# A change to a kernel

A Trainium2 kernel in raw Bass. Each change is traced through the code before it is run; then its result is given, and at the end why.

## The inputs

The reference program's inputs, by name, type and shape:

~~~text
x: float32 [10000, 512]
src: int32 [2500]
dst: int32 [2500]
edge_attr_8: float32 [2500, 8]
edge_weight: float32 [2500]
node_vec: float32 [10000]
L0_gnn_ln_g: float32 [512]
L0_gnn_ln_b: float32 [512]
L0_gnn_Wq: float32 [512, 512]
L0_gnn_bq: float32 [512]
L0_gnn_Wk: float32 [512, 512]
L0_gnn_bk: float32 [512]
L0_gnn_Wv: float32 [512, 512]
L0_gnn_bv: float32 [512]
L0_gnn_W1: float32 [512, 512]
L0_gnn_b1: float32 [512]
L0_gnn_W2: float32 [512, 512]
L0_gnn_b2: float32 [512]
L0_ffn_Wr: float32 [512, 4]
L0_ffn_br: float32 [4]
L0_ffn_Wgate: float32 [4, 512, 4]
L0_ffn_bgate: float32 [4, 4]
L0_ffn_W1: float32 [16, 512, 32]
L0_ffn_W3: float32 [16, 512, 32]
L0_ffn_W2: float32 [16, 32, 512]
L1_gnn_W0_1: float32 [512, 512]
L1_gnn_W1_1: float32 [512, 512]
L1_gnn_b1: float32 [512]
L1_gnn_W0_2: float32 [512, 512]
L1_gnn_W1_2: float32 [512, 512]
L1_gnn_b2: float32 [512]
L1_ffn_router_w: float32 [512, 8]
L1_ffn_w1: float32 [8, 512, 32]
L1_ffn_b1: float32 [8, 32]
L1_ffn_w2: float32 [8, 32, 512]
L1_ffn_b2: float32 [8, 512]
L1_ffn_gamma: float32 [8, 512]
L1_ffn_beta: float32 [8, 512]
~~~

## The kernel

This version passes the check below. Parts that the changes do not touch are left out, as marked.

~~~python
from contextlib import ExitStack
import concourse.bass as bass
from concourse import mybir
F32 = mybir.dt.float32
F32R = mybir.dt.float32r
BF16 = mybir.dt.bfloat16
I32 = mybir.dt.int32
ALU = mybir.AluOpType
ACT = mybir.ActivationFunctionType
X_AXIS = mybir.AxisListType.X
P = 128
D = 512
KC = D // P
N = 10000
NG = 20
T = 4
GR = T * P
# ... lines 18 to 23 left out
ET = 20
EG = ET // T
EP = ET * P
HEADS = 8
HD = D // HEADS
# ... lines 29 to 36 left out
LOGITS = 2 * EXPERTS1
# ... lines 38 to 53 left out
class Steps:
    def __init__(self, eng, sem, base=0):
        self.eng, self.sem, self.base, self.n = eng, sem, base, 0
    def __call__(self, ins):
        ins.then_inc(self.sem, 1)
        self.n += 1
        return ins
    def settle(self):
        self.eng.wait_ge(self.sem, self.base + self.n)
    def link(self, ins):
        self(ins)
        self.settle()
# ... lines 66 to 70 left out
    def sb(self, name, shape, dt=F32):
        return self.stack.enter_context(self.nc.sbuf_tensor(f"{self.tag}_{name}", shape, dt, side=self.side))
    def ps(self, name):
        return self.stack.enter_context(self.nc.psum_tensor(f"{self.tag}_{name}", [P, D], F32))
    def sem(self, name):
        self.sems.append(self.nc.alloc_semaphore(name=f"{self.tag}_{name}"))
        return self.sems[-1]
# ... lines 78 to 84 left out
class Ranking:
# ... lines 86 to 105 left out
        for half in range(2):
# ... lines 107 to 111 left out
    def compare_act(self, act_, x, t):
        n = 2 * self.made_before(x, t, "act")
        for half in range(2):
            if n + half:
                act_.wait_ge(self.compared["act"], n + half)
            act_.activation(self.junk["act"], self.row[x][:, half * HALF:half * HALF + HALF].bitcast(F32), ACT.Sign,
                            bias=self.key[x][:, t:t + 1].bitcast(F32), scale=-1.0,
                            accum_out=self.count[x][:, t, half:half + 1]).then_inc(self.compared["act"], 1)
# ... lines 120 to 139 left out
class Softmax:
# ... lines 141 to 173 left out
    def part(self, v, g, n):
# ... lines 175 to 180 left out
        elif n < 3:
            half = slice((n - 1) * GR // 2, n * GR // 2)
# ... lines 183 to 200 left out
class Early:
    def __init__(self, c):
        self.x = [c.sb(f"x{n}", [P, T, D]) for n in range(2)]
        self.wr, self.wr_in = c.sb("wr", [P, KC, P], F32R), c.sb("wr_in", [P, KC, SETS * 4])
# ... lines 205 to 211 stand in the diff
            [c.sem(f"weight_{n}{i}") for i in range(4)] for n in ("in", "high", "low"))
    STATS = 2 * T + 2
    def norm(self, act_, n):
        act_.wait_ge(self.shifted, 2 * n + 2)
        for t in range(T):
            act_.activation(self.x[n][:, t, :], self.x[n][:, t, :], ACT.Identity, bias=self.shift[n][:, t:t + 1],
                            scale=self.gain[n][:, t:t + 1]).then_inc(self.normed, 1)
def attention_phase(nc, a, k, keep, hi, lo):
    with ExitStack() as stack:
# ... lines 221 to 226 left out
        with ExitStack() as inner:
            cr = Core(nc, inner, "rank", side="right")
            r = Ranking(cr, {e: value[:, n, late:late + HALF // 2].bitcast(BF16) for n, e in enumerate(("dve", "act"))})
            r.w12_out = cr.sem("w12_out")
# ... lines 231 to 241 left out
        early = Early(Core(nc, keep, "early", side="right"))
# ... lines 243 to 250 left out
def sort_sources(nc, a, k, r, hi, lo, bias, headsel, headsel2):
    with ExitStack() as stack:
# ... lines 253 to 265 left out
        w12 = stage[0]
# ... lines 267 to 278 left out
        hi_made, split_done = c.sem("hi_made"), c.sem("split_done")
        block = stack.enter_context(nc.Block())
        @block.sync
        def _(sp):
# ... lines 283 to 297 left out
            sp.dma_start(k.rec_s[EP:EP + 1, :], no_slot[0:1, 0:REC_S]).then_inc(stored, 16)
# ... lines 299 to 309 stand in the diff
            pool.iota(numbers[:], pattern=[[2, EP]], base=KEY_BASE + 1, channel_multiplier=0).then_inc(numbered, 1)
            pool.iota(own_numbers[:], pattern=[[2 * P, ET]], base=KEY_BASE, channel_multiplier=2).then_inc(numbered, 1)
            m = Steps(pool, rec_made)
# ... lines 313 to 315 left out
            pool.iota(empty_row[:], pattern=[[0, NT]], base=EP, channel_multiplier=1).then_inc(tails_made, 1)
# ... lines 317 to 323 left out
            s = Steps(pool, made)
# ... lines 325 to 340 left out
            s.link(pool.affine_select(out=k.ident[:], in_=k.ident[:], compare_op=ALU.not_equal, fill=1.0,
                                      base=0, pattern=[[-1, P]], channel_multiplier=1))
            s.link(pool.affine_select(out=headsel[:], in_=headsel[:], compare_op=ALU.is_ge, fill=0.0, base=0,
                                      pattern=[[P, KC], [-HD, HEADS]], channel_multiplier=1))
            s.link(pool.affine_select(out=headsel[:], in_=headsel[:], compare_op=ALU.is_ge, fill=0.0, base=HD - 1,
                                      pattern=[[-P, KC], [HD, HEADS]], channel_multiplier=-1))
            s.link(pool.affine_select(out=headsel2, in_=headsel2, compare_op=ALU.is_ge, fill=0.0, base=0,
                                      pattern=[[1, D]], channel_multiplier=-HD))
            s.link(pool.affine_select(out=headsel2, in_=headsel2, compare_op=ALU.is_ge, fill=0.0,
                                      base=HD - 1, pattern=[[-1, D]], channel_multiplier=HD))
# ... lines 351 to 428 left out
def project_edges(nc, a, k, stack, r, hi, lo, bias, headsel, headsel2, soft, spreads, value):
# ... lines 430 to 432 left out
    st = {x: c.sb(f"st_{x}", [P, T, 6]) for x in "sd"}
    mv = {x: c.sb(f"mv_{x}", [P, T, 2]) for x in "sd"}
    ve = {x: c.sb(f"ve_{x}", [P, T]) for x in "sd"}
    r1 = {x: c.sb(f"r1_{x}", [P, T]) for x in "sd"}
    r2 = {x: c.sb(f"r2_{x}", [P, T]) for x in "sd"}
    shift = {x: c.sb(f"shift_{x}", [P, T]) for x in "sd"}
# ... lines 439 to 444 left out
    w12 = rows["s"]
# ... lines 446 to 454 left out
    stats = {x: c.sem(f"stats_{x}") for x in "sd"}
    pow_done = {x: c.sem(f"pow_done_{x}") for x in "sd"}
    normed = {x: c.sem(f"normed_{x}") for x in "sd"}
    turned = {x: c.sem(f"turned_{x}") for x in "sd"}
    hi_made = {x: c.sem(f"hi_made_{x}") for x in "sd"}
# ... lines 460 to 464 left out
        c.sem(n) for n in ("diagonal_made", "diagonal_summed", "flags_ready"))
    slots_out, slots_in = c.sem("slots_out"), c.sem("slots_in")
    repeats_made, repeated, spreads_made, attr_wide = (
        c.sem(n) for n in ("repeats_made", "repeated", "spreads_made", "attr_wide"))
# ... lines 469 to 472 left out
    by_dve, by_act = ([t for t in range(ET) if r.maker[t] == e] for e in ("dve", "act"))
# ... lines 474 to 490 left out
    def _(pool):
# ... lines 492 to 495 left out
        def power(g, x, n):
            pool.wait_ge(stats[x], NST * g + (4 if n == 0 else 7))
            pool.tensor_tensor((r1, r2)[n][x][:], ve[x][:], k.half_neg[:, 0:T], ALU.pow).then_inc(pow_done[x], 1)
# ... lines 499 to 537 left out
    def statistics(v, g, x, first=0):
        s = Steps(v, stats[x], NST * g)
        s.link(statistics0(v, g, x, range(first, T)))
        for t in range(T):
            ins = v.bn_aggr(mv[x][:, t, :], st[x][:, t, :])
            if t == T - 1:
                s.link(ins)
        var, mean = mv[x][:, :, 1], mv[x][:, :, 0]
        s(v.tensor_scalar(shift[x][:], mean, -1.0, None, ALU.mult))
        s(v.tensor_scalar(ve[x][:], var, 1e-5, None, ALU.add))
        return s
# ... lines 549 to 561 left out
    def split_lo(v, g, x, t):
        v.wait_ge(hi_made[x], 4 * g + t + 1)
        v.tensor_tensor(xl[x][:, :, t * P:t * P + P], bank(g, x, t)[:].rearrange("p (c n) -> p c n", n=P),
                        xh[x][:, :, t * P:t * P + P].bitcast(F32), ALU.subtract).then_inc(lo_made[x], 1)
    @block.vector
    def _(v):
# ... lines 568 to 582 left out
        def compare(g, n):
            if g < 3:
                for t in by_dve[3 * g + n:3 * g + n + 1]:
                    r.compare_dve(v, "d", t)
# ... lines 587 to 605 left out
        for cc in range(KC):
# ... lines 607 to 622 left out
        for g in range(EG):
# ... lines 624 to 635 left out
            for cc in range(KC):
# ... lines 637 to 642 left out
                if not last and cc == 0:
                    s = statistics(v, g + 1, "s")
                if not last and cc == 1:
                    statistics2(v, g + 1, "s", s)
                if not last and cc == 2:
# ... lines 648 to 667 stand in the diff
                if g:
# ... lines 669 to 674 stand in the diff
                    number_ranks(range(10, ET))
        v.wait_ge(score_out, EG + 1)
# ... lines 677 to 680 left out
        def w12_split(cc):
            v.wait_ge(w12_high, cc + 1)
            v.tensor_tensor(lo["wq"][:, cc, :], w12[:, cc, :], hi["wq"][:, cc, :].bitcast(F32), ALU.subtract)\
             .then_inc(w12_low, 1)
        w12_split(0)
        w12_split(1)
        for part in range(4):
            soft.part(v, EG - 1, part)
        w12_split(2)
        w12_split(3)
# ... lines 691 to 693 left out
    def norm(act_, g, x, t):
        if t == 0:
            act_.wait_ge(stats[x], NST * g + NST)
        act_.activation(rows[x][:, t, :], rows[x][:, t, :], ACT.Identity, bias=shift[x][:, t:t + 1],
                        scale=r2[x][:, t:t + 1]).then_inc(normed[x], 1)
    def split_hi(act_, g, x, t):
        act_.wait_ge(turned[x], 4 * g + t + 1 + 4)
        act_.activation(xh[x][:, :, t * P:t * P + P], bank(g, x, t)[:].rearrange("p (c n) -> p c n", n=P),
                        ACT.Copy).then_inc(hi_made[x], 1)
    @block.scalar
    def _(act_):
        def copy_flags(x, i):
# ... lines 706 to 711 stand in the diff
        act_.sem_inc(v_out, 4)
        for t in range(T):
            norm(act_, 0, "s", t)
        for t in range(T):
            split_hi(act_, 0, "s", t)
        for t in range(T):
            norm(act_, 0, "d", t)
        for g in range(EG):
# ... lines 720 to 734 left out
            act_.wait_ge(score_out, g + 1)
            act_.activation(soft.score[:], p_attr[:], ACT.Copy).then_inc(attr_out, 1)
# ... lines 737 to 744 stand in the diff
            for cc in range(KC):
                if not last:
                    split_hi(act_, g + 1, "s", cc)
                if g in flagged and cc == 1:
                    copy_flags(flagged[g], EG - 1)
# ... lines 750 to 765 stand in the diff
        for kc in range(KC):
            last = pe.transpose(bank(g, x, t)[:, kc * P:kc * P + P], rows[x][:, t, kc * P:kc * P + P], k.ident[:])
# ... lines 768 to 774 left out
    def _(pe):
# ... lines 776 to 786 left out
        pe.sem_inc(attr_turned, 1)
        pe.sem_inc(score_done, 2)
        pe.sem_inc(turned["s"], 4)
        pe.sem_inc(turned["d"], 4)
# ... lines 791 to 841 left out
def aggregate_values(nc, a, k, stack, hi, lo, early, soft, spreads, value):
# ... lines 843 to 846 left out
    w12 = hi["wq"], lo["wq"]
# ... lines 848 to 851 left out
    spread, weighted, summed, hi_made, lo_made = (c.sem(n) for n in ("spread", "weighted", "summed", "hi_made", "lo_made"))
# ... lines 853 to 856 left out
    def _(v):
# ... lines 858 to 865 left out
        def low(g, cc):
            v.wait_ge(hi_made, 4 * g + cc + 1)
            v.tensor_tensor(al[g % 2][:, cc, :], value[:, cc, g * GR + 1:g * GR + GR + 1], ah[g % 2][:, cc, :].bitcast(F32),
                            ALU.subtract).then_inc(lo_made, 1)
        statistic = Steps(v, early.stats)
        def statistics(n, part):
            if part < 2:
                v.wait_ge(early.x_in[n], 16)
                for t in range(2 * part, 2 * part + 2):
                    statistic(v.bn_stats(early.st[n][:, t, :], early.x[n][:, t, :]))
                return
            statistic.settle()
            for t in range(T):
                statistic(v.bn_aggr(early.mv[n][:, t, :], early.st[n][:, t, :]))
            statistic.settle()
            statistic(v.tensor_scalar(early.shift[n][:], early.mv[n][:, :, 0], -1.0, None, ALU.mult))
            statistic(v.tensor_scalar(early.ve[n][:], early.mv[n][:, :, 1], 1e-5, None, ALU.add))
            assert statistic.n == early.STATS * (n + 1)
        def scales(n):
            v.wait_ge(early.pow_done, n + 1)
            v.tensor_scalar(early.gain[n][:], early.rs[n][:], 1.0, None, ALU.add).then_inc(early.shifted, 1)
            v.tensor_tensor(early.shift[n][:], early.shift[n][:], early.rs[n][:], ALU.mult).then_inc(early.shifted, 1)
        scan(0, 0)
        for cc in range(1, KC):
# ... lines 890 to 892 left out
        for g in range(EG):
            for t in range(T):
# ... lines 895 to 901 left out
                if g == EG - 1:
                    if t < 2:
                        statistics(0, t)
                    if t == 1:
                        statistics(0, 2)
                    if t >= 2:
                        statistics(1, t - 2)
                    if t == 2:
                        scales(0)
# ... lines 911 to 917 stand in the diff
            for cc in range(KC):
# ... lines 919 to 921 left out
                act_.activation(ah[g % 2][:, cc, :], value[:, cc, g * GR + 1:g * GR + GR + 1], ACT.Copy).then_inc(hi_made, 1)
            for n, source, high, _, _ in coming[g - 1:g] if g else ():
                act_.wait_ge(early.weight_in[n], 16)
                for part in range(KC):
                    act_.activation(high[:, part, :], source[:, part, :], ACT.Copy).then_inc(early.weight_high[n], 1)
        early.norm(act_, 0)
    @block.gpsimd
    def _(pool):
        for n, source, high, low_, _ in coming:
            for part in range(KC):
# ... lines 932 to 940 stand in the diff
            pool.wait_ge(stored[n], 16 + 16 * ET // 2)
# ... lines 942 to 947 stand in the diff
            n, at = 4 * g + cc, slice(g * GR, g * GR + GR)
# ... lines 949 to 953 left out
        def product(g, t):
            pe.wait_ge(row_out, 4 * g + t + 1)
            for cc in range(KC):
# ... lines 957 to 959 left out
                last = split3(pe, po[t % 2][:], (ah[g % 2][:, cc, sl], al[g % 2][:, cc, sl]),
                              (w12[0][:, cc, :], w12[1][:, cc, :]), cc == 0, cc == KC - 1)
            last.then_inc(row_done, 1)
        for cc in range(KC):
# ... lines 964 to 970 left out
    def _(sp):
        for n in range(2):
            sp.sem_inc(stored[n], 16)
        sp.sem_inc(row_out, 2)
        sp.dma_start(k.values[EP:EP + P, :], k.b12[:]).then_inc(empty_rows, 16)
        for n, source, _, _, name in coming:
            sp.dma_start(source, chunks(a[name])).then_inc(early.weight_in[n], 16)
# ... lines 978 to 987 left out
def chunks(source):
    return source.rearrange("(c p) n -> p c n", p=P)
def dense0_phase(nc, a, k, hi, lo, early):
    with ExitStack() as stack:
# ... lines 992 to 996 left out
        val, val_in = early.val, early.val_in
        xf = c.sb("xf", [P, T, D])
        xh, xl = ([c.sb(f"{n}{i}", [P, KC, GR], F32R) for i in range(2)] for n in ("xh", "xl"))
        logit_t = c.sb("logit_t", [2 * SETS * 4, GR])
# ... lines 1001 to 1013 stand in the diff
        expert = c.sb("expert", [P, D])
# ... lines 1015 to 1029 left out
        consts, router_made, expert_made, routed_in = (c.sem(n) for n in ("consts", "router_made", "expert_made", "routed_in"))
# ... lines 1031 to 1033 left out
        means_made, squares_made = c.sem("means_made"), c.sem("squares_made")
        stats = [c.sem(f"stats{n}") for n in range(3)]
        shift_made = [c.sem(f"shift_made{n}") for n in range(2)]
        dev_made = c.sem("dev_made")
        pow_done = [c.sem(f"pow_done{n}") for n in range(3)]
        x0_normed = early.normed
        x1_made, x1_normed, x2_made, y_made = (c.sem(n) for n in ("x1_made", "x1_normed", "x2_made", "y_made"))
# ... lines 1041 to 1047 left out
        NSTAT, NROUTE = 4, 25
# ... lines 1049 to 1054 left out
        def _(sp):
            sp.sem_inc(y_out[0], 16)
            sp.sem_inc(y_out[1], 16)
            sp.dma_start(rbias[:], a["e_br"].broadcast_to([P, SETS * 4])).then_inc(routed_in, 16)
# ... lines 1059 to 1070 left out
            sp.dma_start(w2_stage, chunks(a["e_w2"])).then_inc(w2_in, 16)
# ... lines 1072 to 1078 left out
            sp.wait_ge(slots_in, 16)
            for n in range(2):
# ... lines 1081 to 1094 stand in the diff
                    s.link(pool.affine_select(out=m[:], in_=m[:], compare_op=ALU.is_ge, fill=0.0,
                                              base=HID1 - 1 - off, pattern=[[-1, D]], channel_multiplier=HID1))
            def power(g, n):
                pool.wait_ge(stats[n], NSTAT * g + 4 if n < 2 else 2 * g + 1)
                pool.tensor_tensor(rs[n][:], ve[n][:], k.half_neg[:, 0:T], ALU.pow).then_inc(pow_done[n], 1)
            def gather(g, t):
                pool.wait_ge(x1_made, 4 * g + t + 1)
                gather_values(pool, k, early, g, t)
            def body(i, c_):
                g = i * XS + c_
                if in_range(i, c_, 1) and g:
                    power(g + 1, 1)
                if in_range(i, c_, 2):
                    power(g + 2, 0)
                if in_range(i, c_, -1):
                    power(g - 1, 2)
# ... lines 1111 to 1113 left out
                if g < ET // 2:
                    for t in range(2 * g, 2 * g + 2):
# ... lines 1116 to 1126 stand in the diff
                gather(2, t)
            pool.iota(own_place[:], pattern=[[P, ET]], base=0, channel_multiplier=1).then_inc(place_made, 1)
            pool.wait_ge(place_made, 1)
            bodies(pool, body)
            power(NG - 1, 2)
        def statistics(v, g, u, n, first=0):
            s = Steps(v, stats[n], NSTAT * g)
            for t in range(first, tiles(g)):
                ins = v.bn_stats(st[n][:, t, :], x[u][:, t, :])
            s.link(ins)
            hold(v)
            for t in range(tiles(g)):
                ins = v.bn_aggr(mv[n][:, t, :], st[n][:, t, :])
            s.link(ins)
            s(v.tensor_scalar(shift[n][:], mv[n][:, :, 0], -1.0, None, ALU.mult))
            s(v.tensor_scalar(ve[n][:], mv[n][:, :, 1], 1e-5, None, ALU.add))
        @block.vector
        def _(v):
            v.sem_inc(hidden, 2)
            v.sem_inc(x2_made, 2)
            v.sem_inc(hl_made, 2)
            def constants():
                v.memset(wr[:, :, 2 * SETS * 4:P].bitcast(F32), 0.0).then_inc(router_made, 1)
# ... lines 1150 to 1156 stand in the diff
                if in_range(i, c_, -1):
                    v.wait_ge(x0_normed, 4 * g)
                hold(v)
                for t in range(2):
                    v.bn_stats(st[0][:, t, :], x[c_ % XS][:, t, :])
            def front0(i, c_, whole=True):
                if whole:
                    front0_begin(i, c_)
                statistics(v, i * XS + c_, c_ % XS, 0, 2)
            def front0_end(g):
                v.wait_ge(pow_done[0], g + 1)
                v.tensor_scalar(gain[:], rs[0][:], 1.0, None, ALU.add).then_inc(shift_made[0], 1)
                v.tensor_tensor(shift[0][:], shift[0][:], rs[0][:], ALU.mult).then_inc(shift_made[0], 1)
            def front1_begin(i, c_):
                g = i * XS + c_
                v.wait_ge(x1_made, 4 * g + tiles(g) + 4)
# ... lines 1173 to 1177 left out
            def front1(i, c_):
                statistics(v, i * XS + c_, c_ % XS, 1, 2)
            def front1_end(g):
                v.wait_ge(pow_done[1], g + 1)
                v.tensor_tensor(shift[1][:], shift[1][:], rs[1][:], ALU.mult).then_inc(shift_made[1], 1)
# ... lines 1183 to 1202 left out
            def add(g, u, t):
                v.wait_ge(x0_normed, 4 * g + t + 1)
                v.wait_ge(val_in[t], 16 * g + 16)
                v.tensor_tensor(x[u][:, t, :], x[u][:, t, :], val[:, t, :], ALU.add).then_inc(x1_made, 1)
# ... lines 1207 to 1239 left out
            def routing(g, between):
                s = Steps(v, route, NROUTE * g)
                def link(ins):
                    s.link(ins)
                    if s.n in between:
                        between[s.n]()
                        s.settle()
# ... lines 1247 to 1284 left out
            def body(i, c_):
                g, u, u2, n1 = i * XS + c_, c_ % XS, (c_ + 2) % XS, (c_ + 1) % 2
# ... lines 1287 to 1294 stand in the diff
                    low(g + 1, n1, 0)
                low_hidden(g, 0)
                if front:
# ... lines 1298 to 1300 left out
                if front:
# ... lines 1302 to 1305 left out
                if behind:
                    back_variance(i, c_ - 1)
                if front:
                    front0_end(g + 2)
                low_hidden(g, 1)
                if behind:
# ... lines 1312 to 1318 left out
                if front:
                    for t in range(tiles(g + 2)):
                        add(g + 2, u2, t)
                    front1_begin(i, c_ + 2)
                scale_gate(g, 3)
# ... lines 1324 to 1329 stand in the diff
                back(g, u, 2)
# ... lines 1331 to 1357 stand in the diff
            bodies(v, body)
# ... lines 1359 to 1363 left out
        def _(act_):
            def norm0(g, u, t):
                if t == 0:
                    act_.wait_ge(shift_made[0], 2 * g + 2)
                act_.activation(x[u][:, t, :], x[u][:, t, :], ACT.Identity, bias=shift[0][:, t:t + 1],
                                scale=gain[:, t:t + 1]).then_inc(x0_normed, 1)
            def norm1(g, u):
                act_.wait_ge(shift_made[1], g + 1)
                for t in range(tiles(g)):
                    act_.wait_ge(turned, 4 * g + t + 1)
                    act_.activation(xf[:, t, :], x[u][:, t, :], ACT.Identity, bias=shift[1][:, t:t + 1],
                                    scale=rs[1][:, t:t + 1]).then_inc(x1_normed, 1)
# ... lines 1376 to 1400 left out
            def squares(i, c_, ts=range(T)):
# ... lines 1402 to 1405 left out
                for t in ts:
                    act_.activation(squared[:, t, :], x[u][:, t, :], ACT.Square, bias=less_mean[:, t:t + 1],
                                    accum_out=square_sum[:, t:t + 1]).then_inc(squares_made, 1)
            def finish(g, u, t):
                if t == 0:
                    act_.wait_ge(stats[2], 2 * g + 2)
                act_.wait_ge(y_out[t % 2], 32 * g + 16 * (t // 2) + 16)
                act_.activation(y[:, t % 2, :], x[u][:, t, :], ACT.Identity, bias=shift[2][:, t:t + 1],
                                scale=rs[2][:, t:t + 1]).then_inc(y_made, 1)
            def body(i, c_):
                g, n1 = i * XS + c_, (c_ + 1) % 2
                u, u1, u2 = (c_ - 1) % XS, (c_ + 1) % XS, (c_ + 2) % XS
                front, mid, behind = in_range(i, c_, 2), in_range(i, c_, 1), in_range(i, c_, -1)
# ... lines 1419 to 1435 left out
                if behind:
                    finish(g - 1, u, 0)
                if front:
# ... lines 1439 to 1443 left out
                if front:
# ... lines 1445 to 1448 left out
                if behind:
                    finish(g - 1, u, 1)
# ... lines 1451 to 1465 stand in the diff
            act_.activation(w["w2"][0][:], w2_stage, ACT.Copy).then_inc(w2_high, 1)
            bodies(act_, body)
            squares(0, NG - 1, range(tiles(NG - 1)))
            for t in range(tiles(NG - 1)):
                finish(NG - 1, (NG - 1) % XS, t)
        @block.tensor
        def _(pe):
            pe.sem_inc(turned, 4)
            pe.sem_inc(down_done, 4)
            pe.sem_inc(mix_turned, 1)
# ... lines 1476 to 1594 left out
def messages(nc, k, tag, source, weight, jobs, table, beside, empty_rows=False):
    with ExitStack() as stack:
# ... lines 1597 to 1606 left out
        scaled, turned, summed, hi_made, lo_made, done, row_out = (
# ... lines 1608 to 1751 left out
def conv_phase(nc, a, k, prep, w11):
    with ExitStack() as stack:
# ... lines 1754 to 1758 left out
        consts, w12_in, w12_high, w12_low = (c.sem(n) for n in ("consts", "w12_in", "w12_high", "w12_low"))
# ... lines 1760 to 1784 left out
        added = c.sem("added")
# ... lines 1786 to 1856 left out
        def _(v):
# ... lines 1858 to 1898 left out
            for n in range(2):
                half = slice(2 * n, 2 * n + 2)
# ... lines 1901 to 1991 left out
def expert_weights(nc, a, k, c, ci, x):
# ... lines 1993 to 2000 left out
    x.square = c.sb("square", [P, EXPERTS1])
# ... lines 2002 to 2018 left out
    arrived, chain, consts, turned, gram_done, square_done, zeroed = (
        ci.sem(n) for n in ("arrived", "chain", "consts", "turned", "gram_done", "square_done", "zeroed"))
# ... lines 2021 to 2041 left out
    def constants(pool):
# ... lines 2043 to 2046 left out
        def band(m, base, pattern, mult, width):
            s.link(pool.affine_select(out=m, in_=m, compare_op=ALU.is_ge, fill=0.0, base=base,
                                      pattern=pattern, channel_multiplier=mult))
            s.link(pool.affine_select(out=m, in_=m, compare_op=ALU.is_ge, fill=0.0, base=width - 1 - base,
                                      pattern=[[-q, n] for q, n in pattern], channel_multiplier=-mult))
# ... lines 2052 to 2056 left out
        s(pool.affine_select(out=x.earlier[:], in_=x.earlier[:], compare_op=ALU.is_gt, fill=0.0, base=0,
                             pattern=[[1, EXPERTS1], [-1, EXPERTS1]], channel_multiplier=0))
# ... lines 2059 to 2090 left out
        elif n in (3, 4):
# ... lines 2092 to 2097 left out
        elif n in (5, 6):
# ... lines 2099 to 2101 left out
        elif n in (7, 8):
# ... lines 2103 to 2158 left out
        elif n in (13, 14):
# ... lines 2160 to 2196 left out
def dense1_phase(nc, a, k, ex, out):
    with ExitStack() as stack:
# ... lines 2199 to 2207 left out
        own_sum, less_mean, square_sum, ve, rs, spread_sq = (
            c.sb(n, [P, T]) for n in ("own_sum", "less_mean", "square_sum", "ve", "rs", "spread_sq"))
        pair = [c.sb(f"pair{n}", [P, T, 2]) for n in range(XS)]
        base = [c.sb(f"base{n}", [P, T, LOGITS]) for n in range(2)]
# ... lines 2212 to 2218 left out
        msq, var2, rs2 = c.sb("msq", [P, T]), c.sb("var2", [P, T, 2]), c.sb("rs2", [P, T, 2])
# ... lines 2220 to 2224 left out
        coef_t = c.sb("coef_t", [P, GR], F32R)
        pu, pq = ([c.ps(f"{n}{i}") for i in range(2)] for n in ("pu", "pq"))
# ... lines 2227 to 2233 stand in the diff
        relu_done, gains, affine, summed = (c.sem(n) for n in ("relu_done", "gains", "affine", "summed"))
        means, squares_made, stats, pow_done, shifted, normed = (
            c.sem(n) for n in ("means", "squares_made", "stats", "pow_done", "shifted", "normed"))
# ... lines 2237 to 2254 left out
        def later(i, c_):
            return in_range(i, c_, -1)
# ... lines 2257 to 2285 left out
        def _(pool):
# ... lines 2287 to 2294 left out
            def power(g):
                pool.wait_ge(stats, g + 1)
                pool.tensor_tensor(rs[:], ve[:], k.half_neg[:, 0:T], ALU.pow).then_inc(pow_done, 1)
            def power2(g):
                pool.wait_ge(vars_, NVAR * g + NVAR)
                pool.tensor_tensor(rs2[:].rearrange("p t n -> p (t n)"), var2[:].rearrange("p t n -> p (t n)"),
                                   k.half_neg[:, 0:T * 2], ALU.pow).then_inc(pow2_done, 1)
            def body(i, c_):
# ... lines 2303 to 2305 left out
                if in_range(i, c_, 2):
                    power(g + 2)
# ... lines 2308 to 2311 left out
            power(0)
            gather(0, 2)
            power(1)
            bodies(pool, body)
        @block.scalar
        def _(act_):
# ... lines 2318 to 2325 stand in the diff
                g, u = i * XS + c_, c_ % XS
                act_.wait_ge(y_in[u][t], i * 16 + 16 * (c_ // XS + 1))
                if t == 0:
                    act_.wait_ge(gains, g + 1)
                act_.activation(x3[u][:, t, :], x3[u][:, t, :], ACT.Copy, scale=gain[:, t:t + 1]).then_inc(affine, 1)
# ... lines 2331 to 2341 stand in the diff
                g, u = i * XS + c_, c_ % XS
                if t == 0:
                    act_.wait_ge(shifted, NSHIFT * g + 2)
                if later(i, c_):
                    act_.wait_ge(turned, 4 * g - 4 + t + 1)
                act_.activation(xf[:, t, :], x3[u][:, t, :], ACT.Identity, bias=pair[u][:, t, 1:2],
                                scale=pair[u][:, t, 0:1]).then_inc(normed, 1)
# ... lines 2349 to 2367 left out
            def body(i, c_):
                g, n, n1 = i * XS + c_, c_ % 2, (c_ + 1) % 2
                front, mid, main, behind = (in_range(i, c_, ahead) for ahead in (2, 1, 0, -1))
# ... lines 2371 to 2401 left out
                if front:
# ... lines 2403 to 2405 left out
                    square(i, c_ + 2, 1)
                if mid and tiles(g + 1) == T:
                    high(g + 1, n1, 3)
                if behind:
                    weighted_high(g - 1, 1)
                if front:
                    square(i, c_ + 2, 2)
                    if tiles(g + 2) == T:
                        square(i, c_ + 2, 3)
                if mid:
                    small_copy(g + 1)
                elif main:
                    small_copy(g + 1)
                if in_range(i, c_, 3):
                    for t in range(tiles(g + 3)):
                        half(i, c_ + 3, t)
# ... lines 2422 to 2431 stand in the diff
                high(0, 0, t - 1)
            high(0, 0, T - 1)
            for t in range(T):
                half(0, 1, t)
            small_copy(0)
            for t in range(T):
                square(0, 1, t)
            for t in range(T):
                half(0, 2, t)
            bodies(act_, body)
        @block.vector
        def _(v):
            v.sem_inc(mul_done, 16)
            v.memset(parts[:, :, 3 * TERMS:P].bitcast(F32), 0.0).then_inc(consts, 1)
            v.memset(terms[:, :, TERMS - 1:TERMS], 1.0).then_inc(consts, 1)
            for n in range(2):
                v.memset(base[n][:, :, 0:EXPERTS1], 0.0).then_inc(consts, 1)
                v.memset(place[:, n, :], float(n)).then_inc(consts, 1)
            v.wait_ge(consts, 6)
# ... lines 2451 to 2458 left out
            def mean_of(i, c_):
                g = i * XS + c_
                v.wait_ge(relu_done, 4 * g + tiles(g))
                if later(i, c_):
                    v.wait_ge(squares_made, 4 * g)
                    v.wait_ge(shifted, NSHIFT * g)
                v.tensor_scalar(less_mean[:], own_sum[:], -1.0 / D, None, ALU.mult).then_inc(means, 1)
            def sum_(i, c_, t):
                g, n, u = i * XS + c_, c_ % 2, c_ % XS
                v.wait_ge(affine, 4 * g + t + 1)
                v.wait_ge(relu_done, 4 * g + t + 1)
                v.tensor_tensor(x3[u][:, t, :], x3[u][:, t, :], own[n][:, t, :], ALU.add).then_inc(summed, 1)
            def variance_of(i, c_):
                g = i * XS + c_
                v.wait_ge(squares_made, 4 * g + tiles(g))
                if later(i, c_):
                    v.wait_ge(pow_done, g)
                v.tensor_scalar(ve[:], square_sum[:], 1.0 / D, 1e-5, ALU.mult, ALU.add).then_inc(stats, 1)
# ... lines 2477 to 2502 left out
            def logits_of(g, n):
                v.wait_ge(small_turned, g + 1)
                if not (isinstance(g, int) and g == 0):
                    v.wait_ge(vars_, NVAR * g)
                    v.wait_ge(route, NROUTE * g)
                v.tensor_tensor(logit[:], small()[:, :, 0:LOGITS], base[n][:], ALU.add).then_inc(logit_made, 1)
            def routing(g, n):
                s = Steps(v, route, NROUTE * g)
                choice = logit[:, :, 0:EXPERTS1]
                pairs = [P, T, EXPERTS1, EXPERTS1]
                v.wait_ge(logit_made, g + 1)
                s.link(v.tensor_reduce(top[:], choice, X_AXIS, ALU.max))
                s(v.tensor_tensor(prob[:], choice, wide(top[:]), ALU.subtract))
                s.link(v.tensor_tensor(wins[:], choice.unsqueeze(2).broadcast_to(pairs),
                                       choice.unsqueeze(3).broadcast_to(pairs), ALU.subtract))
                s.link(v.tensor_tensor(wins[:], wins[:], ex.earlier[:].unsqueeze(1).broadcast_to(pairs), ALU.is_gt))
                s.link(v.tensor_reduce(rank[:], wins[:], X_AXIS, ALU.add))
                s(v.tensor_tensor(chosen[n][:], rank[:].unsqueeze(2).broadcast_to(S4),
                                  place[:].unsqueeze(1).broadcast_to(S4), ALU.is_equal))
                v.wait_ge(exp_done, g + 1)
                s.link(v.scalar_tensor_tensor(gate[n][:], rank[:], 1.0, prob[:], ALU.is_le, ALU.mult))
                s.link(v.tensor_reduce(total[:], gate[n][:], X_AXIS, ALU.add))
                s.link(v.reciprocal(total[:], total[:]))
                s.link(v.tensor_tensor(gate[n][:], gate[n][:], wide(total[:]), ALU.mult))
                assert s.n == NROUTE
# ... lines 2528 to 2562 left out
            def finish(i, c_, t):
                g, u = i * XS + c_, c_ % XS
                v.wait_ge(x_done, 4 * g + t + 1)
                if later(i, c_):
                    v.wait_ge(out_done[t], 16 * g)
                v.tensor_tensor(res[:, t, :], x3[u][:, t, :], pox[t][:], ALU.mult).then_inc(mul_done, 1)
                v.wait_ge(one_done, 4 * g + t + 1)
                v.wait_ge(mul_done, 8 * g + 2 * t + 1 + 16)
                v.tensor_tensor(res[:, t, :], res[:, t, :], po1[t][:], ALU.add).then_inc(mul_done, 1)
            def body(i, c_):
                g, n, n1 = i * XS + c_, c_ % 2, (c_ + 1) % 2
                front, mid, main, behind = (in_range(i, c_, ahead) for ahead in (2, 1, 0, -1))
# ... lines 2575 to 2610 left out
                if behind:
                    weighted_low(g - 1, 1)
                if front:
# ... lines 2614 to 2617 left out
                if behind:
                    finish(i, c_ - 1, 0)
                if main:
                    variance(g, n)
                if mid:
                    logits_of(g + 1, n1)
                if behind:
                    for t in range(1, tiles(g - 1)):
# ... lines 2626 to 2633 stand in the diff
            shifts(0, 0)
            for t in range(T):
                low(0, 0, t)
# ... lines 2637 to 2645 stand in the diff
            pe.wait_ge(consts, 6)
            def turn(g, t):
                pe.wait_ge(normed, 4 * g + t + 1)
# ... lines 2649 to 2720 left out
            def body(i, c_):
                g, n, n1 = i * XS + c_, c_ % 2, (c_ + 1) % 2
                mid, main, behind = (in_range(i, c_, ahead) for ahead in (1, 0, -1))
# ... lines 2724 to 2780 left out
        k.w12 = dram("w12", [D, D])
# ... lines 2782 to 2784 left out
        k.half_neg = c.sb("half_neg", [P, 32])
# ... lines 2786 to 2851 left out
~~~

## The check

Each version is built for the chip and then run in the instruction-level simulator with its race detector on. The run must end, and the outputs must be finite and agree with the reference within bounds. A version can fail by a data race, a semaphore race, a deadlock, NaN or inf, wrong values, a read of memory that it has not written, or a refusal by the build. The simulator fills memory that was never written with NaN and refuses most reads of bytes that still belong to an earlier tile.

## Change 1, to the kernel above

~~~diff
--- before.py
+++ after.py
@@ -205,7 +205,10 @@
         self.st, self.mv = ([c.sb(f"{n}{i}", [P, T, w]) for i in range(2)] for n, w in (("st", 6), ("mv", 2)))
         self.ve, self.rs, self.shift, self.gain = (
             [c.sb(f"{n}{i}", [P, T]) for i in range(2)] for n in ("ve", "rs", "shift", "gain"))
-        self.stats, self.pow_done, self.shifted, self.normed = (c.sem(n) for n in ("stats", "pow_done", "shifted", "normed"))
+        self.st1, self.mv1 = c.sb("sum_st", [P, T, 6]), c.sb("sum_mv", [P, T, 2])
+        self.ve1, self.rs1, self.shift1 = (c.sb(n, [P, T]) for n in ("sum_ve", "sum_rs", "sum_shift"))
+        self.stats, self.pow_done, self.shifted, self.normed, self.added = (
+            c.sem(n) for n in ("stats", "pow_done", "shifted", "normed", "added"))
         self.x_in = [c.sem(f"x_in{n}") for n in range(2)]
         self.val, self.val_in = c.sb("val", [P, T, D]), [c.sem(f"val_in{t}") for t in range(T)]
         self.weight_in, self.weight_high, self.weight_low = (
@@ -299,11 +302,12 @@
             sp.dma_start(k.rec_d[EP:EP + 1, :], no_slot[0:1, 0:REC_D]).then_inc(stored, 16)
             for x in "sd":
                 sp.dma_start(k.slots[x].rearrange("(p n) o -> p (n o)", p=P), empty_row[:]).then_inc(stored, 16)
-            sp.wait_ge(hi_made, 4 * KC)
-            sp.dma_start(chunks(k.w12), w12[:]).then_inc(r.w12_out, 16)
             sp.wait_ge(stored, 16 * 4)
             sp.wait_ge(scattered, ET * 16)
             sp.dma_start(k.rec["s"][:], k.rec_s[0:EP, :].rearrange("(t p) w -> p t w", p=P)).then_inc(sorted_in, 16)
+            sp.wait_ge(hi_made, 4 * KC)
+            sp.dma_start(chunks(k.w12), w12[:]).then_inc(r.w12_out, 16)
+            sp.wait_ge(r.w12_out, 16)
             sp.wait_ge(sorted_in, 16)
         @block.gpsimd
         def _(pool):
@@ -648,20 +652,20 @@
                     statistics3(v, g + 1, "s", s)
                 if g and cc:
                     soft.part(v, g - 1, cc - 1)
-                if cc >= 2:
-                    compare(g, cc - 2)
+                if cc == 2:
+                    compare(g, 0)
             if last:
                 soft.part(v, g - 1, 3)
             else:
-                compare(g, 2)
                 split_lo(v, g + 1, "s", 0)
             v.wait_ge(attr_out, g + 1)
             v.wait_ge(score_done, 4 * g + 4 + 2)
             v.tensor_tensor(soft.score[:], p_score[:], soft.score[:], ALU.mult).then_inc(score_out, 1)
             if not last:
                 widen(g + 1)
+                compare(g, 1)
+                split_lo(v, g + 1, "s", 1)
                 statistics0(v, g + 1, "d", range(2))
-                split_lo(v, g + 1, "s", 1)
                 s = statistics(v, g + 1, "d", 2)
                 split_lo(v, g + 1, "s", 2)
                 statistics2(v, g + 1, "d", s)
@@ -669,6 +673,7 @@
                     soft.part(v, g - 1, 3)
                 statistics3(v, g + 1, "d", s)
                 split_lo(v, g + 1, "s", 3)
+                compare(g, 2)
                 if g == 1:
                     number_ranks(range(0, 10))
                 if g == 2:
@@ -706,6 +711,9 @@
             n = i + EG * "sd".index(x)
             act_.wait_ge(diagonal_summed, n + 1)
             act_.activation(same[x][:, i * GR + 1:(i + 1) * GR + 1], pk[n % 2][:], ACT.Copy).then_inc(flags_ready, 1)
+        def compare(g, i):
+            if g < 3 and 4 * g + i < len(by_act):
+                r.compare_act(act_, "d", by_act[4 * g + i])
         def w12_split(cc):
             act_.wait_ge(w12_in, 16)
             act_.activation(hi["wq"][:, cc, :], w12[:, cc, :], ACT.Copy).then_inc(w12_high, 1)
@@ -737,8 +745,8 @@
             for i in range(KC):
                 if g in flagged:
                     copy_flags(flagged[g], i)
-                if g < 3 and 4 * g + i < len(by_act):
-                    r.compare_act(act_, "d", by_act[4 * g + i])
+                if i < 3:
+                    compare(g, i)
             if not last:
                 for t in range(T):
                     norm(act_, g + 1, "s", t)
@@ -750,16 +758,18 @@
                 act_.wait_ge(v_done, 4 * g + cc + 1)
                 act_.activation(value[:, cc, g * GR + 1:g * GR + GR + 1], pp[cc % 2][:], ACT.Identity,
                                 bias=bias[:, 2, cc:cc + 1]).then_inc(v_out, 1)
+                if cc == 0:
+                    compare(g, 3)
                 if not last and cc == KC - 1:
                     for t in range(T):
                         norm(act_, g + 1, "d", t)
                 if last and cc == 0:
                     soft.high(act_, g - 1)
-                if last and cc < 2:
-                    w12_split(2 * cc)
-                    w12_split(2 * cc + 1)
-                if last and cc == 2:
+                if last and cc == 1:
                     soft.exponents(act_, EG - 1)
+                if last and cc in (0, 2):
+                    w12_split(cc)
+                    w12_split(cc + 1)
         soft.high(act_, EG - 1)
     def turn(pe, g, x, t):
         pe.wait_ge(normed[x], 4 * g + t + 1)
@@ -911,7 +921,25 @@
             if g < EG - 1:
                 low(g + 1, KC - 1)
         statistics(1, 2)
+        for t in range(T):
+            v.wait_ge(early.normed, t + 1)
+            v.wait_ge(early.val_in[t], 16)
+            v.tensor_tensor(early.x[0][:, t, :], early.x[0][:, t, :], early.val[:, t, :], ALU.add).then_inc(early.added, 1)
+            if t:
+                v.wait_ge(early.added, t)
+                statistic(v.bn_stats(early.st1[:, t - 1, :], early.x[0][:, t - 1, :]))
+        v.wait_ge(early.added, T)
+        statistic(v.bn_stats(early.st1[:, T - 1, :], early.x[0][:, T - 1, :]))
+        statistic.settle()
+        for t in range(T):
+            statistic(v.bn_aggr(early.mv1[:, t, :], early.st1[:, t, :]))
+        statistic.settle()
+        statistic(v.tensor_scalar(early.shift1[:], early.mv1[:, :, 0], -1.0, None, ALU.mult))
+        statistic(v.tensor_scalar(early.ve1[:], early.mv1[:, :, 1], 1e-5, None, ALU.add))
         scales(1)
+        v.wait_ge(early.pow_done, 3)
+        v.tensor_tensor(early.shift1[:], early.shift1[:], early.rs1[:], ALU.mult).then_inc(early.shifted, 1)
+        v.wait_ge(early.shifted, 5)
     @block.scalar
     def _(act_):
         for g in range(EG):
@@ -932,9 +960,10 @@
                 pool.wait_ge(early.weight_high[n], part + 1)
                 pool.tensor_tensor(low_[:, part, :], source[:, part, :], high[:, part, :].bitcast(F32), ALU.subtract)\
                     .then_inc(early.weight_low[n], 1)
-        for n in range(2):
+        def power(n, out, source):
             pool.wait_ge(early.stats, early.STATS * (n + 1))
-            pool.tensor_tensor(early.rs[n][:], early.ve[n][:], k.half_neg[:, 0:T], ALU.pow).then_inc(early.pow_done, 1)
+            pool.tensor_tensor(out[:], source[:], k.half_neg[:, 0:T], ALU.pow).then_inc(early.pow_done, 1)
+        power(0, early.rs[0], early.ve[0])
         for n, _, _, _, _ in coming:
             pool.wait_ge(early.weight_low[n], KC)
         for n in range(2):
@@ -942,6 +971,8 @@
         pool.wait_ge(empty_rows, 16)
         for t in range(T):
             gather_values(pool, k, early, 0, t)
+        power(1, early.rs[1], early.ve[1])
+        power(2, early.rs1, early.ve1)
     @block.tensor
     def _(pe):
         def spread_weights(g, cc):
@@ -1001,13 +1032,12 @@
         act_out = c.sb("act_out", [P, 2, GR])
         hh, hl = (c.sb(n, [P, KC, GR], F32R) for n in ("hh", "hl"))
         y = c.sb("y", [P, 2, D])
-        st = [c.sb(f"st{n}", [P, T, 6]) for n in range(2)]
-        mv = [c.sb(f"mv{n}", [P, T, 2]) for n in range(2)]
+        st, mv = [c.sb("st0", [P, T, 6]), early.st1], [c.sb("mv0", [P, T, 2]), early.mv1]
         row_sum, less_mean, square_sum = (c.sb(n, [P, T]) for n in ("row_sum", "less_mean", "square_sum"))
         squared = c.sb("squared", [P, T, D], BF16)
-        ve = [c.sb(f"ve{n}", [P, T]) for n in range(3)]
-        rs = [c.sb(f"rs{n}", [P, T]) for n in range(3)]
-        shift = [c.sb(f"shift{n}", [P, T]) for n in range(3)]
+        ve = [c.sb("ve0", [P, T]), early.ve1, c.sb("ve2", [P, T])]
+        rs = [c.sb("rs0", [P, T]), early.rs1, c.sb("rs2", [P, T])]
+        shift = [c.sb("shift0", [P, T]), early.shift1, c.sb("shift2", [P, T])]
         gain = c.sb("gain", [P, T])
         rbias = c.sb("rbias", [P, SETS * 4])
         before = c.sb("before", [P, 4, 4])
@@ -1081,14 +1111,15 @@
                 sp.wait_ge(y_out[n], 16 + 16 * (NT // 2 - n))
         @block.gpsimd
         def _(pool):
+            s = Steps(pool, consts)
+            def order_constant():
+                s.link(pool.memset(before[:], 1.0))
+                s(pool.affine_select(out=before[:], in_=before[:], compare_op=ALU.is_gt, fill=0.0, base=0,
+                                     pattern=[[1, 4], [-1, 4]], channel_multiplier=0))
             def constants():
-                s = Steps(pool, consts)
-                s(pool.memset(before[:], 1.0))
                 s(pool.memset(expert[:], 0.25))
                 s(pool.memset(expert2[:], 0.25))
                 s.settle()
-                s(pool.affine_select(out=before[:], in_=before[:], compare_op=ALU.is_gt, fill=0.0, base=0,
-                                     pattern=[[1, 4], [-1, 4]], channel_multiplier=0))
                 for m, off in ((expert, 0), (expert2, EXPERTS0 * HID1)):
                     s.link(pool.affine_select(out=m[:], in_=m[:], compare_op=ALU.is_ge, fill=0.0, base=off,
                                               pattern=[[1, D]], channel_multiplier=-HID1))
@@ -1116,11 +1147,12 @@
                         pool.indirect_dma_start(k.slots["d"][:, :], bass.IndirectOffsetOnAxis(ap=k.slot_at[:, t:t + 1], axis=0),
                                                 own_place[:, t:t + 1], None, bounds_check=NPAD - 1,
                                                 oob_is_err=False).then_inc(slots_out, 16)
-            pool.sem_inc(x1_made, 4)
+            pool.sem_inc(x1_made, 8)
             pool.sem_inc(pow_done[0], 2)
+            pool.sem_inc(pow_done[1], 1)
+            order_constant()
             for t in range(T):
                 gather(1, t)
-            power(0, 1)
             constants()
             power(1, 1)
             for t in range(T):
@@ -1150,7 +1182,6 @@
                 v.tensor_tensor(fold[:], k.ident[0:2 * SETS * 4, 0:SETS * 4],
                                 k.ident[0:2 * SETS * 4, SETS * 4:2 * SETS * 4], ALU.add).then_inc(router_made, 1)
                 v.memset(parts[:, :, 2 * EXPERTS0:P].bitcast(F32), 0.0).then_inc(router_made, 1)
-                v.wait_ge(routed_in, 16)
             def front0_begin(i, c_):
                 g = i * XS + c_
                 v.wait_ge(x_in[c_ % XS], i * 16 + 16 * (c_ // XS + 1))
@@ -1287,8 +1318,7 @@
                 front, mid, behind = in_range(i, c_, 2), in_range(i, c_, 1), in_range(i, c_, -1)
                 if behind:
                     back_mean(i, c_ - 1)
-                if mid and g:
-                    front1(i, c_ + 1)
+                if mid:
                     front1_end(g + 1)
                 chunk(g, 0)
                 if mid:
@@ -1324,6 +1354,8 @@
                 low_hidden(g, 3)
                 if mid:
                     routing(g + 1, {6: lambda: back(g, u, 0), 10: lambda: back(g, u, 1)})
+                    if front:
+                        front1(i, c_ + 2)
                 else:
                     back(g, u, 0)
                     back(g, u, 1)
@@ -1331,27 +1363,18 @@
                 if tiles(g) == T:
                     back(g, u, 3)
             v.sem_inc(stats[0], 2 * NSTAT)
+            v.sem_inc(stats[1], NSTAT)
             v.sem_inc(shift_made[0], 4)
+            v.sem_inc(shift_made[1], 1)
             constants()
-            add(0, 0, 0)
-            for t in range(T):
-                if t < T - 1:
-                    add(0, 0, t + 1)
-                v.wait_ge(x1_made, 4 + t + 1)
-                if t < T - 1:
-                    v.bn_stats(st[1][:, t, :], x[0][:, t, :])
-            statistics(v, 0, 0, 1, T - 1)
-            front1_end(0)
-            add(1, 1, 0)
-            add(1, 1, 1)
             for t in range(T):
                 low(0, 0, t)
-            add(1, 1, 2)
-            add(1, 1, 3)
+            v.wait_ge(routed_in, 16)
+            v.wait_ge(consts, 2)
+            routing(0, {6: lambda: (add(1, 1, 0), add(1, 1, 1)), 10: lambda: (add(1, 1, 2), add(1, 1, 3))})
             front1_begin(0, 1)
             front1(0, 1)
             v.wait_ge(consts, 8)
-            routing(0, {4: lambda: front1_end(1)})
             v.tensor_tensor(expert_r[:], expert[:], expert2[:], ALU.add).then_inc(expert_made, 1)
             v.wait_ge(w2_high, 1)
             v.tensor_tensor(w["w2"][1][:], w2_stage, w["w2"][0][:].bitcast(F32), ALU.subtract).then_inc(w2_low, 1)
@@ -1451,15 +1474,16 @@
                 tanh(g, 3)
                 if behind:
                     finish(g - 1, u, 2)
-                    finish(g - 1, u, 3)
                 if mid:
                     logits_copy(g + 1)
+                if behind:
+                    finish(g - 1, u, 3)
                 split(g, 3)
                 if mid:
                     softmax_exp(g + 1)
-            early.norm(act_, 1)
             norm1(0, 0)
             high(0, 0, T - 1)
+            early.norm(act_, 1)
             logits_copy(0)
             softmax_exp(0)
             act_.wait_ge(w2_in, 16)
@@ -2227,7 +2251,7 @@
         ptr, psm, pb, px = (c.ps(n) for n in ("ptr", "psm", "pb", "px"))
         pox, po1 = [pu[0], pb, pq[0], pb], [pu[1], px, pq[1], px]
         NSHIFT, NCOEF, NVAR, NROUTE, EXP_STEP = 5, 8, 4, 10, 2
-        consts = c.sem("consts")
+        consts, first_means = c.sem("consts"), c.sem("first_means")
         y_in, own_in = k.y_in, k.own_in
         msg_in = [[c.sem(f"msg_in{n}{t}") for t in range(T)] for n in range(2)]
         out_done = [c.sem(f"out_done{t}") for t in range(T)]
@@ -2318,8 +2342,10 @@
             def half(i, c_, t):
                 g, n = i * XS + c_, c_ % 2
                 act_.wait_ge(msg_in[n][t], i * 32 + 16 * (c_ // 2 + 1))
-                if t == 0 and later(i, c_):
-                    act_.wait_ge(means, g)
+                if t == 0 and g == 1:
+                    act_.wait_ge(first_means, T)
+                elif t == 0 and g:
+                    act_.wait_ge(means, g - 1)
                 act_.activation(own[n][:, t, :], own[n][:, t, :], ACT.Relu, scale=0.5,
                                 accum_out=own_sum[:, t:t + 1]).then_inc(relu_done, 1)
             def scale_y(i, c_, t):
@@ -2331,11 +2357,12 @@
             def square(i, c_, t):
                 g, u = i * XS + c_, c_ % XS
                 act_.wait_ge(summed, 4 * g + t + 1)
-                if t == 0:
-                    act_.wait_ge(means, g + 1)
-                    if later(i, c_):
-                        act_.wait_ge(shifted, NSHIFT * g)
-                        act_.wait_ge(squares_made, 4 * g)
+                if g == 0:
+                    act_.wait_ge(first_means, t + 1)
+                elif t == 0:
+                    act_.wait_ge(means, g)
+                    act_.wait_ge(shifted, NSHIFT * g)
+                    act_.wait_ge(squares_made, 4 * g)
                 act_.activation(squared[:, t, :], x3[u][:, t, :], ACT.Square, bias=less_mean[:, t:t + 1],
                                 accum_out=square_sum[:, t:t + 1]).then_inc(squares_made, 1)
             def norm(i, c_, t):
@@ -2422,10 +2449,11 @@
             for n in range(2):
                 for t in range(T):
                     scale_y(0, n, t)
-            for t in range(T):
+            half(0, 0, 0)
+            for t in range(1, T):
                 half(0, 0, t)
-            for t in range(T):
-                square(0, 0, t)
+                square(0, 0, t - 1)
+            square(0, 0, T - 1)
             norm(0, 0, 0)
             for t in range(1, T):
                 norm(0, 0, t)
@@ -2626,8 +2654,9 @@
                         finish(i, c_ - 1, t)
             gains_of(0, 0)
             gains_of(0, 1)
-            mean_of(0, 0)
             for t in range(T):
+                v.wait_ge(relu_done, t + 1)
+                v.tensor_scalar(less_mean[:, t:t + 1], own_sum[:, t:t + 1], -1.0 / D, None, ALU.mult).then_inc(first_means, 1)
                 sum_(0, 0, t)
             gains_of(0, 2)
             variance_of(0, 0)
@@ -2637,9 +2666,9 @@
             mean_of(0, 1)
             for t in range(T):
                 sum_(0, 1, t)
-            logits_of(0, 0)
             variance_of(0, 1)
             shifts(0, 1)
+            logits_of(0, 0)
             bodies(v, body)
         @block.tensor
         def _(pe):
~~~

### Trace

1. Hunks in order.
 - Early: new tiles `st1`, `mv1`, `ve1`, `rs1`, `shift1` and a semaphore `added`.
 - sort_sources SP: the `k.w12` store moves behind the `rec["s"]` load and gains a wait on `r.w12_out`.
 - project_edges vector: compares 1 and 2 move later, and `split_lo(..., 1)` goes before `statistics0` of "d".
 - project_edges scalar: a `compare` helper; compare 3 goes after the first `v_out`; `soft.exponents` goes between the `w12_split` pairs.
 - aggregate_values: the group 0 add, statistics and shift are computed here; pool gets `power(0..2)`.
 - dense0 tiles: index 1 of `st`, `mv`, `ve`, `rs`, `shift` aliases Early.
 - dense0 pool: `before` is built first, initial increments change, `power(0, 1)` goes.
 - dense0 vector: the `routed_in` wait moves, `front1` moves to the end of the body before, the prologue is rewritten.
 - dense0 scalar: `finish(3)` after `logits_copy`; `early.norm(1)` after `high`.
 - dense1: `first_means` replaces the first `means`; `half`/`square` waits are shifted; `logits_of(0, 0)` is later.

2. w12 store. Does anything before it need `w12_out`? SP waits `stored`, `scattered`, issues the load, then waits `hi_made` 16. None of the printed producers of these waits on `w12_out`. The new wait at 16 matches one DMA.

3. Vector compare 2 at g=2 now stands near the end of that body. The junk is `value[:, 0, late:...]`, and scalar writes `value[:, 0, 1537:2049]` at g=3. Can they overlap unordered? Before that write, scalar issues `norm(4, "s", 0)`, which waits `stats["s"]` at NST*4+NST. Those increments come from `statistics(v, g + 1, "s")`, `statistics2` and `statistics3` in vector's g=3 body, issued behind compare(2,2). The Trainium skill's PSUM page calls the VectorE queue strict FIFO. `number_ranks(range(10, ET))`, which consumes the counts, also stands between; its waits are left out. Ordered through the stats chain.

4. Scalar compare 3. Indices stay 4g+0,1,2 then 4g+3, so `n = 2 * made_before` still rises in issue order. At g=1 compare 3 is scalar's index 7, which `number_ranks(range(0, 10))` does not need. That compare follows v_out(1,0), which needs PE's v_done 5; no printed wait on that path needs vector work after `number_ranks`. The junk of scalar is channel 1 and is written at g=3 by scalar itself.

5. Exponents at the last group. Scalar: cc=0 gives w12_split 0, 1; cc=1 exponents; cc=2 splits 2, 3. Vector: w12_split(0), (1) need `w12_high` 1 and 2, already issued; parts 0 to 3 follow; then splits 2, 3. Exponents waits only on parts that vector reaches without `w12_high` 3. v_out for cc 0 and 1 is issued first, so both `pp` banks are free for PE's cc=2 and 3. No cycle.

6. Vector `split_lo(s, 1)` before `statistics0(d)`. It waits `hi_made` by scalar `split_hi`, which depends on `turned["s"]`, not on stats "d"; norm "d" comes at cc=3. Stats "d" increments keep their order.

7. aggregate statistics counts. `STATS` is 2*4+2=10. Two groups reach 20; the third adds 4 bn_stats, 4 bn_aggr, 2 tensor_scalar, so 30. `power(2)` waits 30. The assert sits inside `statistics` only, at 10 and 20. bn_stats t-1 waits `added` at t, meaning add t-1 is complete; the last waits 4. `settle` precedes aggr and scalars. The DVE page warns that same-engine read-after-write needs a semaphore; each such read has one: `shift1` is multiplied after pow_done 3, which follows stats 30.

8. Deadlock there? Vector add t waits `normed` (scalar norm 0 needs shifted 2, from `scales(0)`, needing pow_done 1 from power(0)) and `val_in[t]` 16. Pool: power(0), weight_low, stored, empty_rows, gathers, power(1), power(2). Stored rows come from the group loop that vector has finished. power(1) needs stats 20, reached before the adds. Then scales(1) waits 2 and the shift waits 3. Closed. Final `shifted` is 2+2+1=5, and `early.norm(1)` needs 4.

9. dense0 counters. `x1_made` starts at 8, formerly 4 plus group 0's 4. gather(1,t) needs 5..8, met; `val` was read by the earlier block's adds, each waited through `added`. gather(2,t) needs 8+t+1, so add(1,t). front1_begin(1) needs 4+4+4=12. stats[1] starts 4, group 1 reaches 8; power(1,1) waits 8. pow_done[1] starts 1, front1_end(1) waits 2. shift_made[1] starts 1, norm1(0) waits 1. All agree.

10. `consts`: before memset 1, affine 2, expert memsets 3 and 4, four band selects to 8. Vector waits 2 before routing(0), which needs `before`, and 8 before `expert_r`. `settle` at 4 covers both memsets. `rbias` is waited by `routed_in` 16 directly ahead of routing.

11. Prologue circle? Scalar: norm1, high, early.norm(1), logits_copy, softmax_exp. Vector: low(0), routing(0) with add(1,·) between steps, keys 6 and 10 as in the body. add(1,t) needs x0_normed 4+t+1, from early.norm(1) already issued ahead of logits_copy, and val_in 32 from gather(1), ahead of pool's power(1,1). No cycle.

12. `front1` early. front1 for g+2 overwrites `shift[1]`, read by norm1(g+1). It follows routing(g+1), whose logits need all rows of group g+1 normalised and turned; the rest of front1_begin is left out. `rs[1]` is rewritten by pool only after those stats. `front1_end(g+1)` opens body g, including g=0. For group 19 tiles are 3, so `range(2, 3)` leaves one bn_stats for `s.link(ins)`.

13. dense1. means after mean_of(g) is now g. half(g) waits g-1, that is mean_of(g-1); g=1 waits first_means 4. square(0,0,t) waits summed t+1 and first_means t+1; vector makes column t after relu_done t+1, then sum_. Scalar issues half 0, half 1, square 0, so vector's t=0 is served. mean_of(0,1) still waits squares_made 4 and shifted 5 before overwriting `less_mean`.

14. Could `g == 1` or truth of `g` misbehave in the loop? Body calls reach half only at g≥3 and square at g≥2; dense0's passing body already tests `and g`. The construction of `bodies` is left out. logits_of(0,0) after shifts(0,1): squares(0,1) follow small_copy(0) on scalar and wait nothing from logits.

15. Space grows by 96+32+48=176 payload bytes in `aggregate_values`; the total cannot be formed. Two more semaphores are added, with the count left out.

16. Weighing: no fault follows from the printed lines. The riskiest new access is vector's compare junk against scalar's value write at g=3, closed by `act_.wait_ge(stats[x], NST * g + NST)`. The forecast is a pass, with residual doubt in omitted waits.

Verdict before the run: it passes the check (chance of passing: 77 in 100).

### Result

The version passed the check. It also gave the right result on a Trainium2 chip.

## Why change 1 passed

A near version failed with a data race:

~~~text
RaceCondition: Single-core race (core 0)
WRITE(qkv_st_s) without proper synchronization with prior op READ(prep_stage0) that updates rank_w12_out to 16, but this WRITE only waited on rank_w12_out >= 0. The prior op is SDMA packets on HWDGE queue of SP (qSPDynamicHW) engines 0,1,2,3,4,5,6,7,8,9,10,11,12,13,14,15 (#23 on engine 0).
Prior Instruction I-79 :  SP DMACopy wait:S[prep_hi_made]>=16 out=[dt.float32@w12_set:[[512, 128], [65536, 4], [1, 512]]] in=[dt.float32@prep_stage0_set:[[2048, 128], [512, 4], [1, 512]]] queue=qSPDynamicHW mode=Copy oob_is_err=True cce_op=AluOpType.bypass single_packet=False ant_dge_precooked=True  update:S[rank_w12_out]+=16
[cut]
~~~

From that version to this one:

~~~diff
--- before.py
+++ after.py
@@ -308,4 +308,5 @@
             sp.wait_ge(hi_made, 4 * KC)
             sp.dma_start(chunks(k.w12), w12[:]).then_inc(r.w12_out, 16)
+            sp.wait_ge(r.w12_out, 16)
             sp.wait_ge(sorted_in, 16)
         @block.gpsimd
~~~

The weak point is the end of `sort_sources`. The `k.w12` store reads `stage[0]`, and once that block ends `project_edges` puts `st_s` on the same bytes. The message names the pair: WRITE(qkv_st_s) against READ(prep_stage0), with `rank_w12_out` waited only to 0.

The change issues the store behind the `rec["s"]` load. In the near version the last SP wait, `sp.wait_ge(sorted_in, 16)`, counts only that earlier load, so nothing shows the store has finished reading. Here `sp.wait_ge(r.w12_out, 16)` stands between the store and the end of the block; the lines that differ are exactly this one.

The kernel before the change printed no such wait there either. Its store was issued before the load, on the same queue. Likely `sorted_in` then covered it: the Trainium skill's DMA page says a semaphore increment lands only after every earlier write from that SDMA engine. The message puts the store on engines 0 to 15; that the load used all 16 too is likely, not printed.

The deciding rule, from the message and the DMA page, is that a compute engine may write memory that an SP DMA reads only once the completion of that DMA, or of a later one on the same queue and the same SDMA engines, has been waited for.

The trace in hindsight. The forecast was right. The pass was reached without its main reason: step 2 tested the added wait only for deadlock and a matching count, never for the reuse of `stage[0]` after the block, and step 16 ranked the compare junk as riskiest. The counts in steps 7, 9, 10 and 13 recount correctly and close the moved arithmetic in `aggregate_values` and both dense phases. Steps 3, 4, 12, 14 and 15 rest partly on left-out lines: `late`, `number_ranks`, the rest of `front1_begin`, `bodies`, and the space and semaphore totals. The result settles those doubts for this build, simulator run and chip run.

To carry over. When a DMA that reads a scratch tile is moved behind another DMA whose semaphore is the last one waited on, check that its own completion is waited for before the block ends and the tile's bytes are reused.
